# A change to a kernel

A Trainium2 kernel in raw Bass. Each change is traced through the code before it is run; then its result is given, and at the end why.

## The inputs

From the reference program:

~~~python
kernel_name = 'mk_cond_resid_d2_seqx_r8_dc9c1e'
~~~

The reference program's inputs, by name, type and shape:

~~~text
x: float32 [32, 128, 128]
cond_1024: float32 [32, 128]
L0_cond_Wxz: float32 [128, 128]
L0_cond_bxz: float32 [128]
L0_cond_Whz: float32 [128, 128]
L0_cond_bhz: float32 [128]
L0_cond_Wxr: float32 [128, 128]
L0_cond_bxr: float32 [128]
L0_cond_Whr: float32 [128, 128]
L0_cond_bhr: float32 [128]
L0_cond_Wxh: float32 [128, 128]
L0_cond_bxh: float32 [128]
L0_cond_Whh: float32 [128, 128]
L0_cond_bhh: float32 [128]
L0_cond_Whq: float32 [128, 128]
L0_cond_bhq: float32 [128]
L1_cond_router_w: float32 [8, 128]
L1_cond_router_t_w: float32 [8, 128]
L1_cond_router_bias: float32 [8]
L1_cond_sw1: float32 [256, 128]
L1_cond_sw3: float32 [256, 128]
L1_cond_sw2: float32 [128, 256]
L1_cond_rw1: float32 [8, 64, 128]
L1_cond_rw2: float32 [8, 128, 64]
~~~

## The kernel

This version passes the check below.

~~~python
from contextlib import ExitStack
import concourse.bass as bass
from concourse import mybir
F32 = mybir.dt.float32
BF16 = mybir.dt.bfloat16
F16 = mybir.dt.float16
U32 = mybir.dt.uint32
ALU = mybir.AluOpType
ACT = mybir.ActivationFunctionType
AX_X = mybir.AxisListType.X
P = 128
B, T, C, E = 32, 128, 128, 8
GS = 8
GT = GS * B
GROUPS = T // GS
TILES = GT // P
PAIR_BANK = (0, 1, 2, 2)
SHARED = 2
PAIRS = 4
WARM_UP = 20
TOP_STEP = 4
EPS = 1e-9
EULER = 2.718281828459045
W_Q = 0
W_SW1 = W_Q + C
W_SW3 = W_SW1 + SHARED * P
W_RW1 = W_SW3 + SHARED * P
W_SW2 = W_RW1 + PAIRS * P
W_RW2 = W_SW2 + SHARED * C
W_ROUTER = W_RW2 + PAIRS * C
W_ROUTER_T = W_ROUTER + E
W_END = W_ROUTER_T + E
S_COND = 0
S_BHQ = S_COND + P
S_RBIAS = S_BHQ + 1
S_IOTA = S_RBIAS + TILES * E
S_BIAS_IN = S_IOTA + TILES * E
S_BIAS_REC = S_BIAS_IN + 3
S_END = S_BIAS_REC + 3
R_KEPT, Z_KEPT, H_RESET, R_UPD, Z_UPD, RW_END = (P * i for i in range(6))
def gru_moe_program(nc: bass.Bass, x_t, w_in, w_rec, w_moe, small, selectors, identity, gate_of_rows, out_t):
    with ExitStack() as ctx:
        def sb(name, shape, dtype=F32):
            return ctx.enter_context(nc.sbuf_tensor(name, shape, dtype))
        def sem(name):
            return ctx.enter_context(nc.semaphore(name))
        def bank(name):
            return ctx.enter_context(nc.psum_tensor(name, [P, 512], F32))
        x_ring = sb("x_ring", [P, 2, GT])
        w_in_sb = sb("w_in_sb", [P, 3 * P])
        w_rec_sb = sb("w_rec_sb", [P, 3 * P])
        w_scaled = sb("w_scaled", [P, RW_END])
        w_rest = sb("w_rest", [P, RW_END])
        w_split = sb("w_split", [P, 3, RW_END], BF16)
        moe_w = sb("moe_w", [P, W_END])
        small_sb = sb("small_sb", [P, S_END])
        sel_sb = sb("sel_sb", [3 * E, PAIRS, P], BF16)
        ident = sb("ident", [P, P], BF16)
        bias_sum = sb("bias_sum", [P, 3])
        bias_rest = sb("bias_rest", [P, 3])
        bias_part = sb("bias_part", [P, 3, 3], BF16)
        bias_t = sb("bias_t", [9, P], BF16)
        gate_rows = sb("gate_rows", [9, 3, GT], BF16)
        zeros = sb("zeros", [P, GT], BF16)
        table_out = sb("table_out", [P, 1])
        tanh_r = sb("tanh_r", [P, B])
        tanh_z = sb("tanh_z", [P, B])
        cand = sb("cand", [P, B])
        reset = sb("reset", [P, B])
        reset_high = sb("reset_high", [P, B], F16)
        reset_low = sb("reset_low", [P, B], F16)
        kept = sb("kept", [P, B])
        kept_high = sb("kept_high", [P, B], F16)
        kept_low = sb("kept_low", [P, B], F16)
        upd = sb("upd", [P, B])
        upd_high = sb("upd_high", [P, B], F16)
        upd_low = sb("upd_low", [P, B], F16)
        g_hist = sb("g_hist", [P, 2, GT])
        x1 = sb("x1", [P, 2, GT])
        silu_tanh = sb("silu_tanh", [P, SHARED, GT])
        silu_a = sb("silu_a", [P, SHARED, GT])
        hid_s = sb("hid_s", [P, 2, SHARED, GT])
        gelu = sb("gelu", [P, PAIRS, GT])
        hid_r = sb("hid_r", [P, PAIRS, GT])
        out_sb = sb("out_sb", [P, 2, GT])
        t_bias = sb("t_bias", [P, TILES, E])
        euler = sb("euler", [P, TILES, E])
        unit = sb("unit", [P, TILES, E])
        epsilon = sb("epsilon", [P, TILES])
        neg_logit = sb("neg_logit", [P, TILES, E])
        exp_neg = sb("exp_neg", [P, TILES, E])
        one_plus = sb("one_plus", [P, TILES, E])
        score = sb("score", [P, TILES, E])
        sel_score = sb("sel_score", [P, TILES, E])
        top8 = sb("top8", [P, TILES, 8])
        top8_at = sb("top8_at", [P, TILES, 8], U32)
        first = sb("first", [P, TILES, E])
        second = sb("second", [P, TILES, E])
        mask = sb("mask", [P, TILES, E])
        chosen = sb("chosen", [P, TILES, E])
        denom = sb("denom", [P, TILES])
        denom_eps = sb("denom_eps", [P, TILES])
        inverse = sb("inverse", [P, TILES])
        gate_scale = sb("gate_scale", [P, TILES])
        even_gate = sb("even_gate", [P, TILES])
        by_score = sb("by_score", [P, TILES, E])
        by_half = sb("by_half", [P, TILES, E])
        combine = sb("combine", [P, TILES, E])
        comb_rest = sb("comb_rest", [P, TILES, E])
        comb_parts = sb("comb_parts", [P, TILES, 3, E], BF16)
        comb_t = sb("comb_t", [3 * E, GT], BF16)
        bank_r, bank_z, bank_h = bank("bank_r"), bank("bank_z"), bank("bank_h")
        work = [bank("work0"), bank("work1"), bank("work2")]
        bank_o = bank("bank_o")
        bank_m = bank("bank_m")
        y_ps = bank_m[:, 0:GT]
        score_ps = bank_m[:, GT:GT + TILES * E]
        bias_ps = bank_m[0:9, 384:384 + P // 2].bitcast(BF16)
        comb_ps = bank_m[0:3 * E, 384:384 + GT // 2].bitcast(BF16)
        small_loaded, w_in_loaded, w_rec_loaded, moe_loaded = sem("small_loaded"), sem("w_in_loaded"), sem("w_rec_loaded"), sem("moe_loaded")
        x_loaded, out_free = [sem("x_loaded0"), sem("x_loaded1")], [sem("out_free0"), sem("out_free1")]
        setup_step, zeroed, bias_split, bias_turned, bias_ready = sem("setup_step"), sem("zeroed"), sem("bias_split"), sem("bias_turned"), sem("bias_ready")
        w_reset_ready, w_gates_ready = sem("w_reset_ready"), sem("w_gates_ready")
        g_init, tb_ps_done, table_ready, moe_scaled = sem("g_init"), sem("tb_ps_done"), sem("table_ready"), sem("moe_scaled")
        r_pre, z_pre, h_pre = sem("r_pre"), sem("z_pre"), sem("h_pre")
        r_ready, z_ready, cand_ready = sem("r_ready"), sem("z_ready"), sem("cand_ready")
        reset_ready, kept_ready, upd_ready = sem("reset_ready"), sem("kept_ready"), sem("upd_ready")
        g_done = sem("g_done")
        y_done, scores_done, comb_t_done = sem("y_done"), sem("scores_done"), sem("comb_t_done")
        silu_pre, gelu_pre, out_done = sem("silu_pre"), sem("gelu_pre"), sem("out_done")
        silu_tanh_done, gelu_done, comb_copied = sem("silu_tanh_done"), sem("gelu_done"), sem("comb_copied")
        x1_done, silu_a_done, hid_s_done, hid_r_done = sem("x1_done"), sem("silu_a_done"), sem("hid_s_done"), sem("hid_r_done")
        final_done, late_gates_done = sem("final_done"), sem("late_gates_done")
        neg_done, score_done, top_done, top_at_done = sem("neg_done"), sem("score_done"), sem("top_done"), sem("top_at_done")
        picked_done, denom_done, inverse_done, scale_done = sem("picked_done"), sem("denom_done"), sem("inverse_done"), sem("scale_done")
        exp_done, one_plus_done, sel_done = sem("exp_done"), sem("one_plus_done"), sem("sel_done")
        constants_set, mask_done, denom_eps_done = sem("constants_set"), sem("mask_done"), sem("denom_eps_done")
        gated_done, combine_done, comb_rest_done, parts_done = sem("gated_done"), sem("combine_done"), sem("comb_rest_done"), sem("parts_done")
        def top_half(t):
            return t.bitcast(BF16)[:, 1::2]
        def over_groups(eng, group):
            group(0, 0, 0)
            group(1, 1, 1)
            with eng.Fori(1, GROUPS // 2 - 1) as pair:
                group(pair * 2, 0, None)
                group(pair * 2 + 1, 1, None)
            group(GROUPS - 2, 0, GROUPS - 2)
            group(GROUPS - 1, 1, GROUPS - 1)
        def has_next(at):
            return at is None or at < GROUPS - 1
        def has_a(at):
            return at is None or at >= 1
        def has_b(at):
            return at is None or at >= 2
        def late_hidden(pair):
            return (bank_r, bank_z)[pair // 2][:, pair % 2 * GT:(pair % 2 + 1) * GT]
        def late_gate(pair):
            return (work[0], work[1], work[2], bank_h)[pair][:, 0:GT]
        block = ctx.enter_context(nc.Block())
        @block.sync
        def _(sp):
            for half in out_free:
                sp.sem_inc(half, 16)
            sp.dma_start(x_ring[:, 0, :], x_t[:, 0:GT]).then_inc(x_loaded[0], 16)
            sp.dma_start(w_in_sb[:, :], w_in).then_inc(w_in_loaded, 16)
            sp.dma_start(x_ring[:, 1, :], x_t[:, GT:2 * GT]).then_inc(x_loaded[1], 16)
            sp.dma_start(moe_w[:, :], w_moe).then_inc(moe_loaded, 16)
            sp.dma_start(sel_sb[:, :, :], selectors).then_inc(moe_loaded, 16)
            def store(k, parity):
                sp.wait_ge(final_done, k - 1)
                sp.dma_start(out_t[:, bass.ds((k - 2) * GT, GT)], out_sb[:, parity, :]).then_inc(out_free[parity], 16)
            def group(k, parity, at):
                if has_a(at) and has_next(at):
                    sp.wait_ge(x1_done, k)
                    sp.dma_start(x_ring[:, 1 - parity, :],
                                 x_t[:, bass.ds((k + 1) * GT, GT)]).then_inc(x_loaded[1 - parity], 16)
                if has_b(at):
                    store(k, parity)
            over_groups(sp, group)
            store(GROUPS, 0)
            store(GROUPS + 1, 1)
            for half in out_free:
                sp.wait_ge(half, 16 + 16 * GROUPS // 2)
        @block.tensor
        def _(pe):
            def recur(dst, col, weights, data, part):
                for m in range(3 - part):
                    last = pe.matmul(dst[:, col:col + B], w_split[:, m, weights:weights + P], data,
                                     start=False, stop=True, skip_group_check=True)
                return last
            def project(dst, gate, parity):
                pe.matmul(dst[:, 0:GT], w_in_sb[:, gate * P:(gate + 1) * P], x_ring[:, parity, :],
                          start=True, stop=True, skip_group_check=True)
                pe.matmul(dst[:, 0:GT], bias_t[:, :], gate_rows[:, gate, :],
                          start=False, stop=True, skip_group_check=True)
            def keep_warm(n):
                for _ in range(n):
                    pe.matmul(bank_o[:, 0:GT], zeros[:, 0:P], zeros[:, :], start=True, stop=True)
            def weights(col, width=P):
                return moe_w[:, col:col + width]
            def read_out(k, a):
                pe.wait_ge(g_done, k * GS)
                if not (type(k) is int and k == 1):
                    pe.wait_ge(comb_copied, k - 1)
                pe.matmul(y_ps, weights(W_Q), g_hist[:, a, :], start=True, stop=True).then_inc(y_done, 1)
            def router(k, a, tile):
                if tile == 0:
                    pe.wait_ge(x1_done, k)
                mm = pe.matmul(score_ps[:, tile * E:(tile + 1) * E], x1[:, a, tile * P:(tile + 1) * P],
                               weights(W_ROUTER, E), start=True, stop=True)
                if tile == TILES - 1:
                    mm.then_inc(scores_done, 1)
            def shared_hidden(k, a, chunk, with_b):
                if with_b:
                    pe.wait_ge(hid_r_done, (k - 2) * PAIRS + chunk + 1)
                dst = work[chunk]
                pe.matmul(dst[:, 0:GT], weights(W_SW1 + chunk * P), x1[:, a, :], start=True, stop=True)
                pe.matmul(dst[:, GT:2 * GT], weights(W_SW3 + chunk * P), x1[:, a, :],
                          start=True, stop=True).then_inc(silu_pre, 1)
            def routed_hidden(k, b, pair):
                if pair == 0:
                    pe.wait_ge(comb_copied, k - 1)
                    pe.wait_ge(hid_s_done, (k - 1) * SHARED)
                elif pair == 3:
                    pe.wait_ge(hid_r_done, (k - 2) * PAIRS + 3)
                dst = work[PAIR_BANK[pair]]
                pe.matmul(dst[:, GT:2 * GT], sel_sb[:, pair, :], comb_t[:, :], start=True, stop=True)
                pe.matmul(dst[:, 0:GT], weights(W_RW1 + pair * P), x1[:, b, :],
                          start=True, stop=True).then_inc(gelu_pre, 1)
            def out_shared(k, b, chunk):
                pe.matmul(bank_o[:, 0:GT], weights(W_SW2 + chunk * C), hid_s[:, b, chunk, :],
                          start=(chunk == 0), stop=False)
            def out_routed(k, pair):
                pe.wait_ge(hid_r_done, (k - 2) * PAIRS + pair + 1)
                mm = pe.matmul(bank_o[:, 0:GT], weights(W_RW2 + pair * C), hid_r[:, pair, :],
                               start=False, stop=(pair == PAIRS - 1))
                if pair == PAIRS - 1:
                    mm.then_inc(out_done, 1)
            def turn_gates(k):
                pe.wait_ge(parts_done, k)
                for tile in range(TILES):
                    mm = pe.transpose(comb_ps[:, tile * P:(tile + 1) * P],
                                      comb_parts[:, tile, :, :].rearrange("p m e -> p (m e)"), ident[:, :])
                mm.then_inc(comb_t_done, 1)
            pe.wait_ge(zeroed, 1)
            keep_warm(WARM_UP)
            pe.wait_ge(bias_split, 1)
            pe.transpose(bias_ps, bias_part[:, :, :].rearrange("p m g -> p (m g)"), ident[:, :]).then_inc(bias_turned, 1)
            pe.wait_ge(x_loaded[0], 16)
            pe.wait_ge(w_in_loaded, 16)
            pe.wait_ge(w_rec_loaded, 16)
            pe.wait_ge(bias_ready, 1)
            cond = small_sb[:, S_COND:S_COND + B]
            project(bank_r, 0, 0)
            pe.matmul(bank_r[:, 0:B], w_rec_sb[:, 0:P], cond,
                      start=False, stop=True, skip_group_check=True).then_inc(r_pre, 1)
            project(bank_z, 1, 0)
            pe.matmul(bank_z[:, 0:B], w_rec_sb[:, P:2 * P], cond,
                      start=False, stop=True, skip_group_check=True).then_inc(z_pre, 1)
            project(bank_h, 2, 0)
            pe.wait_ge(w_reset_ready, 1)
            def group(k, parity, at):
                a, b = 1 - parity, parity
                def fill(slot):
                    if has_a(at):
                        if slot == (0, 0):
                            read_out(k, a)
                        if slot == (1, 0):
                            router(k, a, 0)
                        if slot == (1, 1):
                            router(k, a, 1)
                        if slot in ((2, 1), (3, 1)):
                            shared_hidden(k, a, slot[0] - 2, has_b(at))
                    if has_b(at):
                        pair = {(0, 1): 0, (1, 1): 1, (2, 0): 2, (4, 1): 3}.get(slot)
                        if pair is not None:
                            routed_hidden(k, b, pair)
                        chunk = {(0, 1): 0, (3, 0): 1}.get(slot)
                        if chunk is not None:
                            out_shared(k, b, chunk)
                        pair = {(4, 0): 0, (5, 0): 1, (5, 1): 2, (6, 0): 3}.get(slot)
                        if pair is not None:
                            out_routed(k, pair)
                    elif at is not None:
                        keep_warm(2 if has_a(at) else 3)
                    if has_a(at) and slot == (7, 1):
                        turn_gates(k)
                for s in range(GS):
                    nxt = ((s + 1) % GS) * B
                    for part, data in enumerate((reset_high, reset_low)):
                        pe.wait_ge(reset_ready, (k * GS + s) * 3 + 2 * part + 1)
                        mm = recur(bank_h, s * B, H_RESET, data[:, :], part)
                    mm.then_inc(h_pre, 1)
                    if at == 0 and s == 0:
                        pe.wait_ge(w_gates_ready, 1)
                    if at == 0 and s == GS // 2:
                        pe.wait_ge(moe_scaled, 1)
                        pe.matmul(score_ps[:, 0:E], small_sb[:, S_COND:S_COND + P], weights(W_ROUTER_T, E),
                                  start=True, stop=True).then_inc(tb_ps_done, 1)
                    fill((s, 0))
                    if has_next(at) and s == GS - 1:
                        pe.wait_ge(z_ready, k * GS + GS)
                        project(bank_z, 1, 1 - parity)
                    if has_next(at) or s < GS - 1:
                        pe.wait_ge(kept_ready, (k * GS + s) * 3 + 3)
                        for dst, w in ((bank_r, R_KEPT), (bank_z, Z_KEPT)):
                            for part, data in enumerate((kept_high, kept_low)):
                                recur(dst, nxt, w, data[:, :], part)
                        parts = (upd_high, upd_low)
                        for part, data in enumerate(parts):
                            pe.wait_ge(upd_ready, (k * GS + s) * 3 + 2 * part + 1)
                            mm = recur(bank_r, nxt, R_UPD, data[:, :], part)
                        mm.then_inc(r_pre, 1)
                        for part, data in enumerate(parts):
                            mm = recur(bank_z, nxt, Z_UPD, data[:, :], part)
                        mm.then_inc(z_pre, 1)
                    if has_next(at) and s == GS - 2:
                        pe.wait_ge(x_loaded[1 - parity], x_count(k, parity))
                        pe.wait_ge(r_ready, k * GS + GS)
                        project(bank_r, 0, 1 - parity)
                    if has_next(at) and s == GS - 1:
                        pe.wait_ge(cand_ready, k * GS + GS)
                        project(bank_h, 2, 1 - parity)
                    fill((s, 1))
            def x_count(k, parity):
                return (k + 1 - (1 - parity)) * 8 + 16
            over_groups(pe, group)
            k, a, b = GROUPS, 1, 0
            read_out(k, a)
            routed_hidden(k, b, 0)
            pe.wait_ge(final_done, k - 2)
            out_shared(k, b, 0)
            router(k, a, 0)
            router(k, a, 1)
            routed_hidden(k, b, 1)
            routed_hidden(k, b, 2)
            out_shared(k, b, 1)
            shared_hidden(k, a, 0, True)
            shared_hidden(k, a, 1, True)
            out_routed(k, 0)
            out_routed(k, 1)
            routed_hidden(k, b, 3)
            out_routed(k, 2)
            out_routed(k, 3)
            for pair in range(PAIRS):
                mm = pe.matmul(late_hidden(pair), weights(W_RW1 + pair * P), x1[:, a, :], start=True, stop=True)
                if pair % 2:
                    mm.then_inc(gelu_pre, 2)
            pe.wait_ge(final_done, k - 1)
            pe.wait_ge(hid_s_done, k * SHARED)
            out_shared(k + 1, a, 0)
            out_shared(k + 1, a, 1)
            turn_gates(k)
            pe.wait_ge(comb_copied, k)
            for pair in range(PAIRS):
                pe.matmul(late_gate(pair), sel_sb[:, pair, :], comb_t[:, :], start=True, stop=True).then_inc(late_gates_done, 1)
            for pair in range(PAIRS):
                out_routed(k + 1, pair)
        @block.scalar
        def _(act):
            act.dma_start(small_sb[:, :], small).then_inc(small_loaded, 16)
            act.dma_start(ident[:, :], identity).then_inc(small_loaded, 16)
            act.dma_start(w_rec_sb[:, :], w_rec).then_inc(w_rec_loaded, 16)
            act.dma_start(gate_rows[:, :, :], gate_of_rows).then_inc(small_loaded, 16)
            act.wait_ge(zeroed, 1)
            act.activation(table_out[:, :], zeros[:, 0:1], ACT.Gelu).then_inc(table_ready, 1)
            def silu_gate(k, chunk):
                act.wait_ge(silu_pre, (k - 1) * SHARED + chunk + 1)
                act.activation(silu_tanh[:, chunk, :], work[chunk][:, 0:GT], ACT.Tanh, scale=0.5).then_inc(silu_tanh_done, 1)
            def gelu_of(k, pair, src):
                act.wait_ge(gelu_pre, (k - 2) * PAIRS + pair + 1)
                act.activation(gelu[:, pair, :], src, ACT.Gelu).then_inc(gelu_done, 1)
            def keep_gates(k):
                act.wait_ge(comb_t_done, k - 1)
                act.activation(comb_t[:, :], comb_ps, ACT.Copy).then_inc(comb_copied, 1)
            def group(k, parity, at):
                for s in range(GS):
                    col = s * B
                    act.wait_ge(r_pre, k * GS + s + 1)
                    act.activation(tanh_r[:, :], bank_r[:, col:col + B], ACT.Tanh, scale=0.5).then_inc(r_ready, 1)
                    act.wait_ge(z_pre, k * GS + s + 1)
                    act.activation(tanh_z[:, :], bank_z[:, col:col + B], ACT.Tanh, scale=0.5).then_inc(z_ready, 1)
                    if s == 0 and has_b(at):
                        keep_gates(k)
                    act.wait_ge(h_pre, k * GS + s + 1)
                    act.activation(cand[:, :], bank_h[:, col:col + B], ACT.Tanh).then_inc(cand_ready, 1)
                    if has_a(at) and s in (3, 4):
                        silu_gate(k, s - 3)
                    if has_b(at):
                        for pair in {1: (0,), 2: (1, 2), 5: (3,)}.get(s, ()):
                            gelu_of(k, pair, work[PAIR_BANK[pair]][:, 0:GT])
            over_groups(act, group)
            k = GROUPS
            keep_gates(k)
            for pair in range(3):
                gelu_of(k, pair, work[PAIR_BANK[pair]][:, 0:GT])
            for chunk in range(SHARED):
                silu_gate(k, chunk)
            gelu_of(k, 3, work[PAIR_BANK[3]][:, 0:GT])
            for pair in range(PAIRS):
                gelu_of(k + 1, pair, late_hidden(pair))
            keep_gates(k + 1)
        @block.vector
        def _(dve):
            done = [0]
            def then(ins):
                done[0] += 1
                ins.then_inc(setup_step, 1)
                dve.wait_ge(setup_step, done[0])
            dve.memset(zeros[:, :], 0.0).then_inc(zeroed, 1)
            dve.wait_ge(small_loaded, 48)
            then(dve.tensor_tensor(bias_sum[:, :], small_sb[:, S_BIAS_IN:S_BIAS_REC], small_sb[:, S_BIAS_REC:S_END], ALU.add))
            then(dve.tensor_copy(bias_part[:, 0, :], bias_sum[:, :]))
            then(dve.tensor_tensor(bias_rest[:, :], bias_sum[:, :], bias_part[:, 0, :], ALU.subtract))
            then(dve.tensor_copy(bias_part[:, 1, :], bias_rest[:, :]))
            dve.tensor_tensor(bias_part[:, 2, :], bias_rest[:, :], bias_part[:, 1, :], ALU.subtract).then_inc(bias_split, 1)
            dve.tensor_scalar(g_hist[:, 1, GT - B:GT], small_sb[:, S_COND:S_COND + B], 2.0, None, ALU.mult).then_inc(g_init, 1)
            dve.wait_ge(bias_turned, 1)
            dve.tensor_copy(bias_t[:, :], bias_ps).then_inc(bias_ready, 1)
            def split_weights(lo, hi):
                then(dve.tensor_copy(w_split[:, 0, lo:hi], w_scaled[:, lo:hi]))
                then(dve.tensor_tensor(w_rest[:, lo:hi], w_scaled[:, lo:hi], w_split[:, 0, lo:hi], ALU.subtract))
                then(dve.tensor_copy(w_split[:, 1, lo:hi], w_rest[:, lo:hi]))
                return dve.tensor_tensor(w_split[:, 2, lo:hi], w_rest[:, lo:hi], w_split[:, 1, lo:hi], ALU.subtract)
            def scale_weights(dst, src, n, factor):
                return dve.tensor_scalar(w_scaled[:, dst:dst + n * P], w_rec_sb[:, src:src + n * P], factor, None, ALU.mult)
            dve.wait_ge(w_rec_loaded, 16)
            then(scale_weights(H_RESET, 2 * P, 1, 0.25))
            split_weights(H_RESET, H_RESET + P).then_inc(w_reset_ready, 1)
            def gates_setup():
                scale_weights(R_KEPT, 0, 2, 0.25)
                then(scale_weights(R_UPD, 0, 2, -0.5))
                split_weights(R_KEPT, H_RESET)
                split_weights(R_UPD, RW_END).then_inc(w_gates_ready, 1)
            def experts_setup():
                dve.wait_ge(moe_loaded, 32)
                then(dve.tensor_scalar(moe_w[:, W_Q:W_Q + C], moe_w[:, W_Q:W_Q + C], 0.5, None, ALU.mult))
                dve.tensor_scalar(moe_w[:, W_SW2:W_RW2], moe_w[:, W_SW2:W_RW2], 0.5, None, ALU.mult).then_inc(moe_scaled, 1)
            def keep_cond_scores():
                dve.wait_ge(tb_ps_done, 1)
                for tile in range(TILES):
                    ins = dve.tensor_copy(t_bias[:, tile, :], score_ps[:, 0:E])
                then(ins)
            def residual(k, a):
                dve.wait_ge(y_done, k)
                dve.scalar_tensor_tensor(out=x1[:, a, :], in0=y_ps, scalar=small_sb[:, S_BHQ:S_BHQ + 1],
                                         in1=x_ring[:, a, :], op0=ALU.add, op1=ALU.add).then_inc(x1_done, 1)
            def negate_logits(k):
                dve.wait_ge(scores_done, k)
                dve.scalar_tensor_tensor(out=neg_logit[:, :, :], in0=score_ps.rearrange("p (t e) -> p t e", e=E), scalar=-1.0,
                                         in1=t_bias[:, :, :], op0=ALU.mult, op1=ALU.subtract).then_inc(neg_done, 1)
            def sigmoid_scores(k):
                dve.wait_ge(one_plus_done, k)
                dve.reciprocal(score[:, :, :], one_plus[:, :, :]).then_inc(score_done, 1)
            def sort_scores():
                for tile in range(TILES):
                    ins = dve.max(top8[:, tile, :], sel_score[:, tile, :])
                ins.then_inc(top_done, 1)
            def sorted_experts():
                for tile in range(TILES):
                    ins = dve.max_index(top8_at[:, tile, :], top8[:, tile, :], sel_score[:, tile, :])
                ins.then_inc(top_at_done, 1)
            def pick_two(k):
                dve.wait_ge(top_at_done, k)
                iota = small_sb[:, S_IOTA:S_BIAS_IN].rearrange("p (t e) -> p t e", e=E)
                for n, pick in enumerate((first, second)):
                    ins = dve.tensor_tensor(pick[:, :, :], iota, top8_at[:, :, n:n + 1].broadcast_to([P, TILES, E]), ALU.is_equal)
                ins.then_inc(picked_done, 1)
            def sum_chosen(k):
                dve.wait_ge(mask_done, k)
                for tile in range(TILES):
                    ins = dve.tensor_tensor_reduce(chosen[:, tile, :], mask[:, tile, :], score[:, tile, :], 1.0, 0.0,
                                                   ALU.mult, ALU.add, denom[:, tile:tile + 1])
                ins.then_inc(denom_done, 1)
            def invert_sum(k):
                dve.wait_ge(denom_eps_done, k)
                dve.reciprocal(inverse[:, :], denom_eps[:, :]).then_inc(inverse_done, 1)
                dve.tensor_scalar(even_gate[:, :], denom[:, :], EPS, 0.5, ALU.is_le, ALU.mult)
            def scale_gates(k):
                dve.wait_ge(inverse_done, k)
                dve.scalar_tensor_tensor(out=gate_scale[:, :], in0=denom[:, :], scalar=EPS,
                                         in1=inverse[:, :], op0=ALU.is_gt, op1=ALU.mult).then_inc(scale_done, 1)
            def silu_first(k, chunk):
                dve.wait_ge(silu_tanh_done, (k - 1) * SHARED + chunk + 1)
                dve.scalar_tensor_tensor(out=silu_a[:, chunk, :], in0=silu_tanh[:, chunk, :], scalar=1.0,
                                         in1=work[chunk][:, 0:GT], op0=ALU.add, op1=ALU.mult).then_inc(silu_a_done, 1)
            def silu_second(k, a, chunk):
                dve.wait_ge(silu_a_done, (k - 1) * SHARED + chunk + 1)
                dve.tensor_tensor(hid_s[:, a, chunk, :], silu_a[:, chunk, :],
                                  work[chunk][:, GT:2 * GT], ALU.mult).then_inc(hid_s_done, 1)
            def gate_hidden(k, pair, gate):
                dve.wait_ge(gelu_done, (k - 2) * PAIRS + pair + 1)
                dve.tensor_tensor(hid_r[:, pair, :], gelu[:, pair, :], gate, ALU.mult).then_inc(hid_r_done, 1)
            def finish(k, b):
                dve.wait_ge(out_done, k - 1)
                dve.wait_ge(out_free[b], (k - b) * 8)
                dve.scalar_tensor_tensor(out=out_sb[:, b, :], in0=bank_o[:, 0:GT], scalar=1.0 / 3.0,
                                         in1=x1[:, b, :], op0=ALU.mult, op1=ALU.add).then_inc(final_done, 1)
            def group(k, parity, at):
                a, b = 1 - parity, parity
                def fill(slot):
                    pair = {(1, 1): 0, (2, 1): 1, (3, 0): 2, (5, 1): 3}.get(slot)
                    if has_b(at) and pair is not None:
                        gate_hidden(k, pair, work[PAIR_BANK[pair]][:, GT:2 * GT])
                    if has_a(at):
                        if slot == (0, 1):
                            residual(k, a)
                        if slot == (2, 0):
                            negate_logits(k)
                        if slot == (3, 1):
                            sigmoid_scores(k)
                            silu_first(k, 0)
                        if slot == (TOP_STEP, 0):
                            sort_scores()
                        if slot == (4, 1):
                            dve.wait_ge(top_done, k)
                            silu_first(k, 1)
                            sorted_experts()
                        if slot == (5, 0):
                            pick_two(k)
                        if slot == (5, 1):
                            sum_chosen(k)
                        if slot == (6, 0):
                            invert_sum(k)
                        if slot == (6, 1):
                            scale_gates(k)
                            silu_second(k, a, 1)
                        if slot == (7, 0):
                            silu_second(k, a, 0)
                    if has_b(at) and slot == (7, 1):
                        finish(k, b)
                for s in range(GS):
                    t = k * GS + s
                    before = g_hist[:, parity, (s - 1) * B:s * B] if s else g_hist[:, 1 - parity, GT - B:GT]
                    if at == 0 and s == 0:
                        dve.wait_ge(g_init, 1)
                    else:
                        dve.wait_ge(g_done, t)
                    dve.wait_ge(r_ready, t + 1)
                    for out in (reset_high, reset):
                        dve.scalar_tensor_tensor(out=out[:, :], in0=tanh_r[:, :], scalar=1.0, in1=before,
                                                 op0=ALU.add, op1=ALU.mult).then_inc(reset_ready, 1)
                    dve.wait_ge(z_ready, t + 1)
                    dve.scalar_tensor_tensor(out=kept_high[:, :], in0=tanh_z[:, :], scalar=1.0, in1=before,
                                             op0=ALU.add, op1=ALU.mult).then_inc(kept_ready, 1)
                    dve.wait_ge(reset_ready, t * 3 + 2)
                    dve.tensor_tensor(reset_low[:, :], reset[:, :], reset_high[:, :], ALU.subtract).then_inc(reset_ready, 1)
                    dve.scalar_tensor_tensor(out=kept[:, :], in0=tanh_z[:, :], scalar=1.0, in1=before,
                                             op0=ALU.add, op1=ALU.mult).then_inc(kept_ready, 1)
                    if has_a(at) and s == TOP_STEP:
                        dve.wait_ge(sel_done, k)
                    dve.wait_ge(kept_ready, t * 3 + 2)
                    dve.tensor_tensor(kept_low[:, :], kept[:, :], kept_high[:, :], ALU.subtract).then_inc(kept_ready, 1)
                    fill((s, 0))
                    dve.wait_ge(cand_ready, t + 1)
                    for out in (upd_high, upd):
                        dve.scalar_tensor_tensor(out=out[:, :], in0=tanh_z[:, :], scalar=1.0, in1=cand[:, :],
                                                 op0=ALU.subtract, op1=ALU.mult).then_inc(upd_ready, 1)
                    dve.wait_ge(upd_ready, t * 3 + 2)
                    dve.tensor_tensor(upd_low[:, :], upd[:, :], upd_high[:, :], ALU.subtract).then_inc(upd_ready, 1)
                    dve.scalar_tensor_tensor(out=g_hist[:, parity, s * B:(s + 1) * B], in0=kept[:, :], scalar=0.5,
                                             in1=upd[:, :], op0=ALU.mult, op1=ALU.subtract).then_inc(g_done, 1)
                    if at == 0 and s == 0:
                        gates_setup()
                    if at == 0 and s == GS // 4:
                        experts_setup()
                    if at == 0 and s == GS - 2:
                        keep_cond_scores()
                    fill((s, 1))
            over_groups(dve, group)
            k, a, b = GROUPS, 1, 0
            dve.wait_ge(final_done, k - 2)
            residual(k, a)
            gate_hidden(k, 0, work[PAIR_BANK[0]][:, GT:2 * GT])
            negate_logits(k)
            for pair in (1, 2):
                gate_hidden(k, pair, work[PAIR_BANK[pair]][:, GT:2 * GT])
            for chunk in range(SHARED):
                silu_first(k, chunk)
            for chunk in range(SHARED):
                silu_second(k, a, chunk)
            gate_hidden(k, 3, work[PAIR_BANK[3]][:, GT:2 * GT])
            finish(k, b)
            sigmoid_scores(k)
            dve.wait_ge(sel_done, k)
            sort_scores()
            dve.wait_ge(top_done, k)
            sorted_experts()
            pick_two(k)
            sum_chosen(k)
            invert_sum(k)
            scale_gates(k)
            for pair in range(PAIRS):
                dve.wait_ge(late_gates_done, pair + 1)
                gate_hidden(k + 1, pair, late_gate(pair))
            finish(k + 1, a)
        @block.gpsimd
        def _(pool):
            pool.memset(euler[:, :, :], EULER)
            pool.memset(unit[:, :, :], 1.0)
            pool.memset(epsilon[:, :], EPS).then_inc(constants_set, 1)
            pool.wait_ge(constants_set, 1)
            def group(k, parity, at):
                if not has_a(at):
                    return
                route(k)
            def route(k):
                pool.wait_ge(neg_done, k)
                pool.tensor_tensor(exp_neg[:, :, :], euler[:, :, :], neg_logit[:, :, :], ALU.pow).then_inc(exp_done, 1)
                pool.wait_ge(exp_done, k)
                pool.tensor_tensor(one_plus[:, :, :], exp_neg[:, :, :], unit[:, :, :], ALU.add).then_inc(one_plus_done, 1)
                pool.wait_ge(score_done, k)
                rbias = small_sb[:, S_RBIAS:S_IOTA].rearrange("p (t e) -> p t e", e=E)
                pool.tensor_tensor(sel_score[:, :, :], score[:, :, :], rbias, ALU.add).then_inc(sel_done, 1)
                pool.wait_ge(picked_done, k)
                pool.tensor_tensor(mask[:, :, :], first[:, :, :], second[:, :, :], ALU.add).then_inc(mask_done, 1)
                pool.wait_ge(denom_done, k)
                pool.tensor_tensor(denom_eps[:, :], denom[:, :], epsilon[:, :], ALU.add).then_inc(denom_eps_done, 1)
                pool.wait_ge(scale_done, k)
                for out, data, scale in ((by_score, chosen, gate_scale), (by_half, mask, even_gate)):
                    pool.tensor_tensor(out[:, :, :], data[:, :, :],
                                       scale[:, :].rearrange("p (t e) -> p t e", e=1).broadcast_to([P, TILES, E]),
                                       ALU.mult).then_inc(gated_done, 1)
                pool.wait_ge(gated_done, k * 2)
                pool.tensor_tensor(combine[:, :, :], by_score[:, :, :], by_half[:, :, :], ALU.add).then_inc(combine_done, 1)
                pool.wait_ge(combine_done, k)
                def top(t):
                    return t[:, :, :].bitcast(BF16)[:, :, 1::2]
                pool.tensor_tensor(comb_rest[:, :, :], combine[:, :, :], top(combine), ALU.subtract).then_inc(comb_rest_done, 1)
                pool.tensor_copy(comb_parts[:, :, 0, :], top(combine))
                pool.wait_ge(comb_rest_done, k)
                pool.tensor_tensor(comb_parts[:, :, 2, :], comb_rest[:, :, :], top(comb_rest), ALU.subtract)
                pool.tensor_copy(comb_parts[:, :, 1, :], top(comb_rest)).then_inc(parts_done, 1)
            over_groups(pool, group)
            route(GROUPS)
def kernel(x, cond_1024, L0_cond_Wxz, L0_cond_bxz, L0_cond_Whz, L0_cond_bhz, L0_cond_Wxr, L0_cond_bxr, L0_cond_Whr,
           L0_cond_bhr, L0_cond_Wxh, L0_cond_bxh, L0_cond_Whh, L0_cond_bhh, L0_cond_Whq, L0_cond_bhq,
           L1_cond_router_w, L1_cond_router_t_w, L1_cond_router_bias, L1_cond_sw1, L1_cond_sw3, L1_cond_sw2,
           L1_cond_rw1, L1_cond_rw2):
    import ml_dtypes
    import numpy as np
    import concourse.bacc as _bacc
    from concourse.bass_utils import run_bass_kernel_spmd as _run
    def arr(a):
        return np.asarray(a)
    def side_by_side(*parts):
        return np.ascontiguousarray(np.concatenate(parts, axis=1))
    rw1 = arr(L1_cond_rw1).reshape(E * 64, C).T
    sw2 = arr(L1_cond_sw2).T.reshape(SHARED, P, C).transpose(1, 0, 2).reshape(P, SHARED * C)
    rw2 = arr(L1_cond_rw2).transpose(0, 2, 1).reshape(PAIRS, P, C).transpose(1, 0, 2).reshape(P, PAIRS * C)
    iota = np.tile(np.arange(E, dtype=np.float32), (P, TILES))
    chunk_of = np.arange(P) // 64
    select = np.zeros((3, E, PAIRS, P), ml_dtypes.bfloat16)
    for pair in range(PAIRS):
        for e in range(2):
            select[:, 2 * pair + e, pair, chunk_of == e] = 1
    arrays = {
        "x_t": np.ascontiguousarray(arr(x).transpose(2, 1, 0).reshape(C, T * B)),
        "w_in": side_by_side(arr(L0_cond_Wxr).T, arr(L0_cond_Wxz).T, arr(L0_cond_Wxh).T),
        "w_rec": side_by_side(arr(L0_cond_Whr).T, arr(L0_cond_Whz).T, arr(L0_cond_Whh).T),
        "w_moe": side_by_side(arr(L0_cond_Whq).T, arr(L1_cond_sw1).T, arr(L1_cond_sw3).T, rw1, sw2, rw2,
                              arr(L1_cond_router_w).T, arr(L1_cond_router_t_w).T),
        "small": side_by_side(np.tile(arr(cond_1024).T, (1, P // B)), arr(L0_cond_bhq)[:, None],
                              np.tile(arr(L1_cond_router_bias), (P, TILES)), iota,
                              np.stack([arr(L0_cond_bxr), arr(L0_cond_bxz), arr(L0_cond_bxh)], axis=1),
                              np.stack([arr(L0_cond_bhr), arr(L0_cond_bhz), arr(L0_cond_bhh)], axis=1)),
        "selectors": select.reshape(3 * E, PAIRS, P),
        "identity": np.eye(P, dtype=ml_dtypes.bfloat16),
        "gate_of_rows": np.repeat(np.tile(np.eye(3, dtype=ml_dtypes.bfloat16), (3, 1))[:, :, None], GT, axis=2),
    }
    nc = _bacc.Bacc("TRN2", target_bir_lowering=False, num_devices=1)
    args = [nc.dram_tensor(name, a.shape, mybir.dt.from_np(a.dtype), kind="ExternalInput").ap()
            for name, a in arrays.items()]
    out_t = nc.dram_tensor("out_t", (C, T * B), F32, kind="ExternalOutput").ap()
    gru_moe_program(nc, *args, out_t)
    result = _run(nc, [arrays], core_ids=[0])
    return np.ascontiguousarray(np.asarray(result.results[0]["out_t"]).reshape(C, T, B).transpose(2, 1, 0))
~~~

## The check

Each version is built for the chip and then run in the instruction-level simulator with its race detector on. The run must end, and the outputs must be finite and agree with the reference within bounds. A version can fail by a data race, a semaphore race, a deadlock, NaN or inf, wrong values, a read of memory that it has not written, or a refusal by the build. The simulator fills memory that was never written with NaN and refuses most reads of bytes that still belong to an earlier tile.

## Change 1, to the kernel above

~~~diff
--- before.py
+++ after.py
@@ -183,11 +183,9 @@
                 sp.wait_ge(half, 16 + 16 * GROUPS // 2)
         @block.tensor
         def _(pe):
-            def recur(dst, col, weights, data, part):
-                for m in range(3 - part):
-                    last = pe.matmul(dst[:, col:col + B], w_split[:, m, weights:weights + P], data,
-                                     start=False, stop=True, skip_group_check=True)
-                return last
+            def recur(dst, col, weights, data):
+                return pe.matmul(dst[:, col:col + B], w_scaled[:, weights:weights + P], data[:, :],
+                                 start=False, stop=True, skip_group_check=True)
             def project(dst, gate, parity):
                 pe.matmul(dst[:, 0:GT], w_in_sb[:, gate * P:(gate + 1) * P], x_ring[:, parity, :],
                           start=True, stop=True, skip_group_check=True)
@@ -287,10 +285,8 @@
                         turn_gates(k)
                 for s in range(GS):
                     nxt = ((s + 1) % GS) * B
-                    for part, data in enumerate((reset_high, reset_low)):
-                        pe.wait_ge(reset_ready, (k * GS + s) * 3 + 2 * part + 1)
-                        mm = recur(bank_h, s * B, H_RESET, data[:, :], part)
-                    mm.then_inc(h_pre, 1)
+                    pe.wait_ge(reset_ready, k * GS + s + 1)
+                    recur(bank_h, s * B, H_RESET, reset).then_inc(h_pre, 1)
                     if at == 0 and s == 0:
                         pe.wait_ge(w_gates_ready, 1)
                     if at == 0 and s == GS // 2:
@@ -302,18 +298,12 @@
                         pe.wait_ge(z_ready, k * GS + GS)
                         project(bank_z, 1, 1 - parity)
                     if has_next(at) or s < GS - 1:
-                        pe.wait_ge(kept_ready, (k * GS + s) * 3 + 3)
-                        for dst, w in ((bank_r, R_KEPT), (bank_z, Z_KEPT)):
-                            for part, data in enumerate((kept_high, kept_low)):
-                                recur(dst, nxt, w, data[:, :], part)
-                        parts = (upd_high, upd_low)
-                        for part, data in enumerate(parts):
-                            pe.wait_ge(upd_ready, (k * GS + s) * 3 + 2 * part + 1)
-                            mm = recur(bank_r, nxt, R_UPD, data[:, :], part)
-                        mm.then_inc(r_pre, 1)
-                        for part, data in enumerate(parts):
-                            mm = recur(bank_z, nxt, Z_UPD, data[:, :], part)
-                        mm.then_inc(z_pre, 1)
+                        pe.wait_ge(kept_ready, k * GS + s + 1)
+                        recur(bank_r, nxt, R_KEPT, kept)
+                        recur(bank_z, nxt, Z_KEPT, kept)
+                        pe.wait_ge(upd_ready, k * GS + s + 1)
+                        recur(bank_r, nxt, R_UPD, upd).then_inc(r_pre, 1)
+                        recur(bank_z, nxt, Z_UPD, upd).then_inc(z_pre, 1)
                     if has_next(at) and s == GS - 2:
                         pe.wait_ge(x_loaded[1 - parity], x_count(k, parity))
                         pe.wait_ge(r_ready, k * GS + GS)
@@ -537,27 +527,18 @@
                     else:
                         dve.wait_ge(g_done, t)
                     dve.wait_ge(r_ready, t + 1)
-                    for out in (reset_high, reset):
-                        dve.scalar_tensor_tensor(out=out[:, :], in0=tanh_r[:, :], scalar=1.0, in1=before,
-                                                 op0=ALU.add, op1=ALU.mult).then_inc(reset_ready, 1)
+                    dve.scalar_tensor_tensor(out=reset[:, :], in0=tanh_r[:, :], scalar=1.0, in1=before,
+                                             op0=ALU.add, op1=ALU.mult).then_inc(reset_ready, 1)
+                    if has_a(at) and s == TOP_STEP:
+                        dve.wait_ge(sel_done, k)
                     dve.wait_ge(z_ready, t + 1)
-                    dve.scalar_tensor_tensor(out=kept_high[:, :], in0=tanh_z[:, :], scalar=1.0, in1=before,
-                                             op0=ALU.add, op1=ALU.mult).then_inc(kept_ready, 1)
-                    dve.wait_ge(reset_ready, t * 3 + 2)
-                    dve.tensor_tensor(reset_low[:, :], reset[:, :], reset_high[:, :], ALU.subtract).then_inc(reset_ready, 1)
                     dve.scalar_tensor_tensor(out=kept[:, :], in0=tanh_z[:, :], scalar=1.0, in1=before,
                                              op0=ALU.add, op1=ALU.mult).then_inc(kept_ready, 1)
-                    if has_a(at) and s == TOP_STEP:
-                        dve.wait_ge(sel_done, k)
-                    dve.wait_ge(kept_ready, t * 3 + 2)
-                    dve.tensor_tensor(kept_low[:, :], kept[:, :], kept_high[:, :], ALU.subtract).then_inc(kept_ready, 1)
                     fill((s, 0))
                     dve.wait_ge(cand_ready, t + 1)
-                    for out in (upd_high, upd):
-                        dve.scalar_tensor_tensor(out=out[:, :], in0=tanh_z[:, :], scalar=1.0, in1=cand[:, :],
-                                                 op0=ALU.subtract, op1=ALU.mult).then_inc(upd_ready, 1)
-                    dve.wait_ge(upd_ready, t * 3 + 2)
-                    dve.tensor_tensor(upd_low[:, :], upd[:, :], upd_high[:, :], ALU.subtract).then_inc(upd_ready, 1)
+                    dve.scalar_tensor_tensor(out=upd[:, :], in0=tanh_z[:, :], scalar=1.0, in1=cand[:, :],
+                                             op0=ALU.subtract, op1=ALU.mult).then_inc(upd_ready, 1)
+                    dve.wait_ge(upd_ready, t + 1)
                     dve.scalar_tensor_tensor(out=g_hist[:, parity, s * B:(s + 1) * B], in0=kept[:, :], scalar=0.5,
                                              in1=upd[:, :], op0=ALU.mult, op1=ALU.subtract).then_inc(g_done, 1)
                     if at == 0 and s == 0:
~~~

### Trace

1. The hunks in order.
 - `recur`: three or two bf16 passes over `w_split` become one matmul with `w_scaled[:, weights:weights + P]` as stationary operand.
 - PE hidden-state part: it waits `reset_ready >= k*GS+s+1`, makes one matmul of `reset` into `bank_h`, then `h_pre`.
 - PE next-step part: waits on `kept_ready` and `upd_ready` become one per step, and `kept` and `upd` feed `bank_r` and `bank_z`.
 - DVE step: the `*_high` and `*_low` writes go, with the waits `reset_ready t*3+2`, `kept_ready t*3+2` and `upd_ready t*3+2`. `wait_ge(sel_done, k)` moves ahead of `z_ready`, and a wait `upd_ready t+1` stands before the `g_hist` write.

2. Operands of the new matmul. `w_scaled` is F32 `[P, 5*P]` in SBUF, and `reset`, `kept` and `upd` are F32 `[P, B]`. Each output is 32 fp32 columns inside one bank. Both operands are fp32, as in `project`, which multiplies `w_in_sb` by `x_ring`. `start=False` follows a `project` whose first matmul has `start=True` on the same bank, so the written bits of columns 0 to 255 are set and the recurrence adds. Legal.

3. Who writes `w_scaled` before PE reads it? H_RESET is columns 256..383. It is written by `then(scale_weights(H_RESET, 2 * P, 1, 0.25))`, which waits for itself, and `w_reset_ready` comes from a later DVE instruction. PE waits `w_reset_ready` before its first group. R_KEPT and Z_KEPT (0..255) and R_UPD and Z_UPD (384..639) are written in `gates_setup`. The first scale there has no increment, but it is older on the DVE queue than the instruction raising `w_gates_ready`, and DVE is strict FIFO, as the Trainium skill's TensorE page states. PE waits `w_gates_ready` at `at == 0 and s == 0` before the first KEPT matmul. While `gates_setup` writes, PE may read only H_RESET, which is disjoint. No byte is read unwritten.

4. Semaphore counts. Each of `reset`, `kept` and `upd` now increments once per step, so after step t the value is t+1.
 - k=0, s=0: PE waits 1, 1, 1.
 - k=5, s=3: t=43, waits of 44.
 - k=15, s=7: `reset_ready` wait 128 with 128 increments; `has_next` false, so there is no kept or upd wait.
 DVE waits `upd_ready t+1` right after its own increment, which is reachable. No leftover reader uses the old factor of three: the end section names none of these semaphores. Only DVE increments them, so no wait can be met by another source.

5. The lost `kept_ready t*3+2` wait: is `kept` complete when `g_hist` reads it? The reader has `in0=kept`, and between stand `upd` and `wait_ge(upd_ready, t + 1)`. `upd` is younger than `kept` on the same DVE queue, so its completion with strict FIFO implies the write of `kept` is done. The existing setup has the same need in `scale_weights(R_KEPT, 0, 2, 0.25)` before `then(...)` on R_UPD, and its splits read the earlier result. The wait on the younger instruction carries the order here.

6. WAR hazards newly on PE, with t as the step.
 - `kept`: DVE writes step t+1 after `z_ready t+2`. ACT raised that after `z_pre t+2`, which PE raised on the Z_UPD matmul of step t, younger than both KEPT matmuls. PE matmuls complete in program order.
 - `reset`: rewritten after `r_ready t+2`, hence after `r_pre`, on R_UPD of step t, younger than the H_RESET matmul.
 - `upd`: rewritten after `cand_ready t+2`, hence after `h_pre` of step t+1, a matmul younger than Z_UPD of step t.
 At s=7 the same increments exist for nxt=0, so the group edge holds. At the last step nothing is rewritten.

7. WAR on the ACT outputs. ACT rewrites `tanh_r` for t+1 after `r_pre t+2`, which needs `upd_ready t+1`; the `reset` instruction is older on DVE. `tanh_z` is rewritten after `z_pre`, also behind `upd_ready t+1`, and `upd` is its last reader. `cand` is rewritten after `h_pre` of t+1, which needs `reset_ready t+2`, later on DVE than `upd`. Each chain reaches back.

8. PSUM conflicts. Can PE write `bank_r` or `bank_z` while ACT reads step t's columns? KEPT waits `kept_ready t+1`, and `kept` follows DVE waits on both `r_ready t+1` and `z_ready t+1`, so both ACT reads are finished. `bank_h` at step t: `reset` follows `r_ready t+1`, raised by ACT after the step t-1 candidate read on its FIFO queue, so that read is over. The `project` calls keep `r_ready`, `z_ready` and `cand_ready` waits of k*8+8. Banks stay apart.

9. The moved `sel_done` wait. At s=4, DVE stops before `z_ready` until Pool makes `sel_score`. That needs `neg_done` (DVE slot (2,0)), `one_plus_done` and `score_done` (slot (3,1)), all issued earlier on DVE. Pool's own previous route ends with `parts_done`, whose inputs `picked_done`, `denom_done` and `scale_done` belong to the previous group. No cycle. `sort_scores` in slot (4,0) still comes after the wait.

10. Did fill work lean on the removed waits? `sorted_experts` has `top_done`, `pick_two` has `top_at_done`, `sum_chosen` has `mask_done`, `invert_sum` has `denom_eps_done`, `scale_gates` has `inverse_done`, and `silu_second` has `silu_a_done`. `finish` reads `x1[b]` from the preceding group, many `g_done` waits earlier. `even_gate` is older than the instruction raising `scale_done`. None depends on the deleted lines.

11. Values. `g` is 2h; `reset` = 4rh with weight 0.25W; `kept` = 4zh with 0.25W; `upd` = -2(1-z)c with -0.5W; g = 0.5*kept - upd = 2h. The scales match. Full fp32 operands replace the bf16 and f16 splits, so the precision does not fall to a coarser type.

12. Forecast. No fault stands on any schedule traced. The riskiest new access is PE reading `kept` directly while DVE will rewrite it, and `dve.wait_ge(z_ready, t + 1)` through `z_pre` on the Z_UPD matmul closes it. The unused split tensors only cost SBUF space and setup time. The version is expected to pass.

Verdict before the run: it passes the check (chance of passing: 94 in 100).

### Result

The version passed the check.

## Why change 1 passed

A near version failed with a data race:

~~~text
RaceCondition: Single-core race (core 0)
WRITE(tanh_z) without proper synchronization with prior op READ(tanh_z) which is DVE instruction #41, but this WRITE is only synchronized with DVE instructions through #40.
Prior Instruction I-2063 : DVE TensorScalarPtr out=[dt.float16@upd_high_set:[[32, 128], [1, 32]]] in=[dt.float32@tanh_z_set:[[32, 128], [1, 32]], 1, dt.float32@cand_set:[[32, 128], [1, 32]]] op0=AluOpType.subtract reverse0=False op1=AluOpType.mult reverse1=False apply_transpose=False is_tensor_scalar_addr=False is_scalar_tensor_tensor=True is_tensor_tensor_scan=False negate_second_output=False  update:S[upd_ready]++1
[cut]
~~~

From that version to this one (the hunks that bear on the fault; 2 others are left out):

~~~diff
--- before.py
+++ after.py
@@ -308,16 +299,10 @@
                         project(bank_z, 1, 1 - parity)
                     if has_next(at) or s < GS - 1:
-                        pe.wait_ge(kept_ready, (k * GS + s) * 3 + 3)
-                        for dst, w in ((bank_r, R_KEPT), (bank_z, Z_KEPT)):
-                            for part, data in enumerate((kept_high, kept_low)):
-                                recur(dst, nxt, w, data[:, :], part)
-                        parts = (upd_high, upd_low)
-                        for part, data in enumerate(parts):
-                            pe.wait_ge(upd_ready, (k * GS + s) * 3 + 1)
-                            mm = recur(bank_r, nxt, R_UPD, data[:, :], part)
-                        mm.then_inc(r_pre, 1)
-                        for part, data in enumerate(parts):
-                            mm = recur(bank_z, nxt, Z_UPD, data[:, :], part)
-                        mm.then_inc(z_pre, 1)
+                        pe.wait_ge(kept_ready, k * GS + s + 1)
+                        recur(bank_r, nxt, R_KEPT, kept)
+                        recur(bank_z, nxt, Z_KEPT, kept)
+                        pe.wait_ge(upd_ready, k * GS + s + 1)
+                        recur(bank_r, nxt, R_UPD, upd).then_inc(r_pre, 1)
+                        recur(bank_z, nxt, Z_UPD, upd).then_inc(z_pre, 1)
                     if has_next(at) and s == GS - 2:
                         pe.wait_ge(x_loaded[1 - parity], x_count(k, parity))
@@ -543,25 +528,16 @@
                         dve.wait_ge(g_done, t)
                     dve.wait_ge(r_ready, t + 1)
-                    for out in (reset, reset_high):
-                        dve.scalar_tensor_tensor(out=out[:, :], in0=tanh_r[:, :], scalar=1.0, in1=before,
-                                                 op0=ALU.add, op1=ALU.mult).then_inc(reset_ready, 1)
+                    dve.scalar_tensor_tensor(out=reset[:, :], in0=tanh_r[:, :], scalar=1.0, in1=before,
+                                             op0=ALU.add, op1=ALU.mult).then_inc(reset_ready, 1)
+                    if has_a(at) and s == TOP_STEP:
+                        dve.wait_ge(sel_done, k)
                     dve.wait_ge(z_ready, t + 1)
-                    dve.scalar_tensor_tensor(out=kept_high[:, :], in0=tanh_z[:, :], scalar=1.0, in1=before,
-                                             op0=ALU.add, op1=ALU.mult).then_inc(kept_ready, 1)
-                    dve.wait_ge(reset_ready, t * 3 + 2)
-                    dve.tensor_tensor(reset_low[:, :], reset[:, :], reset_high[:, :], ALU.subtract).then_inc(reset_ready, 1)
                     dve.scalar_tensor_tensor(out=kept[:, :], in0=tanh_z[:, :], scalar=1.0, in1=before,
                                              op0=ALU.add, op1=ALU.mult).then_inc(kept_ready, 1)
-                    if has_a(at) and s == TOP_STEP:
-                        dve.wait_ge(sel_done, k)
-                    dve.wait_ge(kept_ready, t * 3 + 2)
-                    dve.tensor_tensor(kept_low[:, :], kept[:, :], kept_high[:, :], ALU.subtract).then_inc(kept_ready, 1)
                     fill((s, 0))
                     dve.wait_ge(cand_ready, t + 1)
-                    for out in (upd, upd_high):
-                        dve.scalar_tensor_tensor(out=out[:, :], in0=tanh_z[:, :], scalar=1.0, in1=cand[:, :],
-                                                 op0=ALU.subtract, op1=ALU.mult).then_inc(upd_ready, 1)
-                    dve.wait_ge(upd_ready, t * 3 + 2)
-                    dve.tensor_tensor(upd_low[:, :], upd[:, :], upd_high[:, :], ALU.subtract).then_inc(upd_ready, 1)
+                    dve.scalar_tensor_tensor(out=upd[:, :], in0=tanh_z[:, :], scalar=1.0, in1=cand[:, :],
+                                             op0=ALU.subtract, op1=ALU.mult).then_inc(upd_ready, 1)
+                    dve.wait_ge(upd_ready, t + 1)
                     dve.scalar_tensor_tensor(out=g_hist[:, parity, s * B:(s + 1) * B], in0=kept[:, :], scalar=0.5,
                                              in1=upd[:, :], op0=ALU.mult, op1=ALU.subtract).then_inc(g_done, 1)
~~~

The change is most exposed at `tanh_z`: ACT rewrites it each step while DVE still needs it for `kept` and `upd`. ACT's write waits on `z_pre`, which PE raises on the Z_UPD matmul, and that matmul comes after `pe.wait_ge(upd_ready, k * GS + s + 1)`. Here `upd` is the only instruction raising `upd_ready` in a step and the last reader of `tanh_z`, so the wait covers every reader.

The near version shows what that prevents. Its loop `for out in (upd, upd_high)` read `tanh_z` twice, but both PE waits were `upd_ready, (k * GS + s) * 3 + 1`, met by `upd` alone. `z_pre` could then release ACT while the `upd_high` instruction still read. The message names that read, a DVE instruction with output `upd_high_set` and update `S[upd_ready]++1`: DVE #41, with the write synchronized only through #40.

The deciding rule is in the message: a write must be ordered after each earlier read, and a count reached by an older instruction does not cover a younger one. Dropping the second reader and waiting for the remaining one makes the count exact. The `tanh_r` chain is the same: `reset` is its sole reader and is older than `upd` on the DVE queue.

The trace in hindsight. The deciding step was 7: it found that `tanh_z` "is rewritten after `z_pre`, also behind `upd_ready t+1`, and `upd` is its last reader", which is the very edge the near version lacked. One detail of step 9 is false: `one_plus_done` is not issued on DVE; Pool raises it, and DVE only waits for it in slot (3,1). Pool's chain up to it waits only on `neg_done` from DVE, so the finding of no cycle stands. Recounted: k=5, s=3 gives t=43 and a wait of 44; k=15, s=7 gives a wait of 128 against 128 increments; R_UPD and Z_UPD span 384 to 639.

The pass settles, for the simulator only, the doubts of steps 5, 6, 8 and 9: `kept` before `g_hist`, the rewriting of `reset`, `kept` and `upd`, the bank conflicts, and the earlier `sel_done` wait. No step rested on left-out lines. Behaviour on a chip was not run.

To carry over. When several reads of a buffer are merged or reordered and the wait counts are rescaled, check that the count which releases the next writer is reached only after the last remaining reader, not after the first instruction that raises the semaphore.
